# A change to a kernel

A Trainium2 kernel in raw Bass. Each change is traced through the code before it is run; then its result is given, and at the end why.

## The inputs

From the reference program:

~~~python
kernel_name = 'mk_xattn_ffn_d1_seqx_r4_db7af0'
~~~

The reference program's inputs, by name, type and shape:

~~~text
x: float32 [8, 256, 256]
ctx_1024: float32 [8, 77, 256]
itok_BxS_0_1023: int32 [8, 256]
itok_BxS2_0_2047: int32 [8, 77]
L0_xattn_q1_w: float32 [256, 256]
L0_xattn_q2_w: float32 [256, 256]
L0_xattn_kv1_w: float32 [512, 256]
L0_xattn_kv2_w: float32 [512, 256]
L0_xattn_proj_w: float32 [256, 256]
L0_xattn_proj_b: float32 [256]
L0_xattn_norm_w: float32 [256]
L0_xattn_lambda_1: float32 [1, 16, 1, 1]
L0_xattn_lambda_2: float32 [1, 16, 1, 1]
L0_ffn_gate_w: float32 [8, 256]
L0_ffn_gate_up_proj: float32 [8, 2048, 256]
L0_ffn_down_proj: float32 [8, 256, 1024]
~~~

## The kernel

This version passes the check below. Parts that the changes do not touch are left out, as marked.

~~~python
from contextlib import ExitStack
import numpy as np
import concourse.bass as bass
from concourse import mybir
F32 = mybir.dt.float32
BF16 = mybir.dt.bfloat16
F16 = mybir.dt.float16
I32 = mybir.dt.int32
U32 = mybir.dt.uint32
ALU = mybir.AluOpType
ACT = mybir.ActivationFunctionType
AX = mybir.AxisListType
P = 128
B, S, D = 8, 256, 256
SK = 77
H, HD = 16, 16
E, FF = 8, 1024
T = B * S
TT = T // P
TPB = S // P
KC = D // P
FC = FF // P
CAP = 512
SUB = CAP // P
NS = (2 * T + E * (CAP - 1)) // CAP
NTP = NS * SUB
CANDS = (288, 304, 320, 352, 384, 448, CAP)
NM = (T - 1) // CANDS[0]
SCALE = HD ** -0.5
VW = HD + 1
W1N, W2N = KC * 2 * FF, FC * D
EW = 2 * (W1N + W2N)
CH = 1024
NCH = (W1N + W2N) // CH
EARLY = 4
STG = 2
ATT = [*range(EARLY * NCH), E * NCH - 2, E * NCH - 1]
LATE = [(n, half * CH // 2) for n in range(EARLY * NCH, E * NCH - 2) for half in range(2)]
LSTG = 4
def moe_attention_kernel(nc, x, ctxT, wqT, wkT, wvT, projT, proj_b, norm_w, lam1, lam2, gateT, w1, w2, out):
    ctx = ExitStack()
    with ctx:
        def sb(name, shape, dt):
            return ctx.enter_context(nc.sbuf_tensor(name, shape, dt))
        def sem(name):
            return ctx.enter_context(nc.semaphore(name))
        WE = sb("WE", [P, E, EW], BF16)
        FB = sb("FB", [P, 26624 // 2], BF16)
# ... lines 49 to 53 left out
        def carver(flat, limit):
            at = [0]
            def take(n, dt=F32, parts=P):
                size = n * (2 if dt in (BF16, F16) else 4) // 2
                size += size % 2
                v = flat[0:parts, at[0]:at[0] + size]
                at[0] += size
                assert at[0] <= limit, (at[0], limit)
                return v if dt == BF16 else v.bitcast(dt)
            return take
# ... lines 64 to 70 left out
        VWP = H * VW + 16
# ... lines 72 to 90 left out
        bn = big(TPB * 2 * 6).rearrange("p (w t n) -> p w t n", w=2, t=TPB)
        mv = big(TPB * 2 * 2).rearrange("p (w t n) -> p w t n", w=2, t=TPB)
        veps = big(TPB * 3).rearrange("p (w t) -> p w t", w=3)
        rstd = big(TPB * 3).rearrange("p (w t) -> p w t", w=3)
        sumsq = big(TPB)
# ... lines 96 to 98 left out
        negh = big(2)
# ... lines 100 to 104 left out
        after = carver(tail, 2 * W1N)
        o_b = after(TPB * D).rearrange("p (t n) -> p t n", t=TPB)
        oT, x2T, sq_junk = after(KC * P), after(KC * P), after(D)
# ... lines 108 to 153 left out
        bank = [ctx.enter_context(nc.psum_tensor(f"bank{i}", [P, 512], F32)) for i in range(8)]
        sc_bank, st_bank, v_bank, ot_bank = bank[0:2], bank[2:4], bank[4:6], bank[4]
        A5, A6, A7 = bank[5], bank[6], bank[7]
        up_bank, y_bank, in_bank, turn_bank = [bank[0:2], bank[2:4]], bank[4:6], bank[6], bank[7]
        QROWS = 3 * HD + 2
        qd = [nc.dram_tensor(f"q_parts{p}", [2, QROWS, H, S], BF16, kind="Internal").ap() for p in range(2)]
        kd = nc.dram_tensor("k_parts", [2, 3 * HD, H, B * SK], BF16, kind="Internal").ap()
        xs = nc.dram_tensor("x_parts", [T + SUB * P, 2 * D], BF16, kind="Internal").ap()
        wd = nc.dram_tensor("w_parts", [P, 2 * W2N], BF16, kind="Internal").ap()
        const_ready = sem("const_ready")
        ctx_in = sem("ctx_in")
        kvw_in = sem("kvw_in")
# ... lines 166 to 171 left out
        kl_ready = sem("kl_ready")
        kd_out = sem("kd_out")
        v_mm = sem("v_mm")
        v_ready = sem("v_ready")
        setup_dve = sem("setup_dve")
        xa_in = sem("xa_in")
        ln1_stats = sem("ln1_stats")
        ln1_var = sem("ln1_var")
        ln1_rstd = sem("ln1_rstd")
        xn_ready = sem("xn_ready")
        xt_mm = sem("xt_mm")
        xnT_ready = sem("xnT_ready")
        q_mm = sem("q_mm")
# ... lines 185 to 198 left out
        o_ready = sem("o_ready")
        ss_ready = sem("ss_ready")
        rms_var = sem("rms_var")
        rms_ready = sem("rms_ready")
        otr_mm = sem("otr_mm")
        oT_ready = sem("oT_ready")
        pj_mm = sem("pj_mm")
        xd_in = sem("xd_in")
        xm1_ready = sem("xm1_ready")
        xm_ready = sem("xm_ready")
        ln2_stats = sem("ln2_stats")
        ln2_var = sem("ln2_var")
        ln2_rstd = sem("ln2_rstd")
        x2_ready = sem("x2_ready")
        x2h_ready = sem("x2h_ready")
        x2l_ready = sem("x2l_ready")
        x2t_mm = sem("x2t_mm")
        x2T_ready = sem("x2T_ready")
        lg_mm = sem("lg_mm")
        lg_ready = sem("lg_ready")
# ... lines 219 to 248 left out
        late_in = [sem(f"late_in{p}") for p in range(LSTG)]
        late_hi = sem("late_hi")
        late_lo = sem("late_lo")
        y_out = [sem(f"y_out{p}") for p in range(2)]
        xg_in = [sem(f"xg_in{p}") for p in range(2)]
        block = ctx.enter_context(nc.Block())
        STEPS = {0: [("XT", 0)], 1: [("SC", 0), ("SC", 1)], 2: [("Q", 0)], 3: [("Q", 1), ("DT", 0)], 4: [("SC", 2), ("SC", 3)],
                 5: [("OT", 0), ("DT", 1), ("SC", 4)], 6: [("PJ", 0), ("SC", 5), ("SC", 6)], 7: [("OT", 1), ("SC", 7)],
                 8: [("PJ", 1), ("SC", 8), ("SC", 9)], 9: [("X2", 0), ("SC", 10), ("SC", 11), ("QI", 0)], 10: [("MT", 0), ("LG", 0)],
                 11: [("X2", 1)], 12: [("LG", 1), ("LS", 0)], 13: [("LN", 0)], 15: [("QI", 1)]}
        at_heads = [(b, h) for b in range(B) for h in ((1, 6, 11, 14) if b in (3, 5) else (1, 6, 11))]
        WAT = {bh: n for n, bh in enumerate(at_heads)}
        AHEAD = {"LS": 3, "LN": 3, "XT": 2, "Q": 2, "QI": 2, "SC": 1, "MT": 1}
        def steps(b, h):
            for kind, i in STEPS.get(h, []):
                bb = b + AHEAD.get(kind, -1)
                if 0 <= bb < B and (bb >= AHEAD.get(kind, 0)):
                    yield kind, i, bb
        def group_at(b, h):
            n = H * b + h - 5
            return divmod(n // 4, 4) if n >= 0 and n % 4 == 0 and n < H * B else None
        def score_group(g):
            u, t = g // 2, g % 2
            return t, range(3 * u, min(3 * u + 3, H))
        def piece(n):
            e, c = n // NCH, n % NCH
            if c < W1N // CH:
                return w1[e, :, c * CH:(c + 1) * CH], c * CH, W1N
            c -= W1N // CH
            return w2[e, :, c * CH:(c + 1) * CH], 2 * W1N + c * CH, W2N
        def parts(n):
            _, o, apart = piece(ATT[n])
            if n >= EARLY * NCH:
                return split[n % 2][:, 0, :], split[n % 2][:, 1, :]
            e = n // NCH
            return WE[:, e, o:o + CH], WE[:, e, o + apart:o + apart + CH]
        def late_parts(j):
            n, at = LATE[j]
            _, o, apart = piece(n)
            return [WE[:, n // NCH, x + at:x + at + CH // 2] for x in (o, o + apart)]
        @block.sync
        def _(sp):
            def load_x(b):
                if 2 * b > 0:
                    sp.wait_ge(xn_ready, 2 * b)
                sp.dma_start(xa, x[b * S:(b + 1) * S, :].rearrange("(t p) n -> p t n", p=P)).then_inc(xa_in, 16)
# ... lines 295 to 308 left out
            def load_piece(n):
                if n >= STG:
                    sp.wait_ge(w_lo, n - STG + 1)
                sp.dma_start(stage[n % STG], piece(ATT[n])[0]).then_inc(stage_in[n % STG], 16)
            def park_piece(n):
                sp.wait_ge(w_lo, n + 1)
                for i in range(2):
                    o = i * W2N + (n - EARLY * NCH) * CH
                    sp.dma_start(wd[:, o:o + CH], split[n % 2][:, i, :]).then_inc(split_out, 16)
            def load_late(j):
                n, at = LATE[j]
                if j >= LSTG:
                    sp.wait_ge(late_lo, j - LSTG + 1)
                sp.dma_start(late_stage[j % LSTG], piece(n)[0][:, at:at + CH // 2]).then_inc(late_in[j % LSTG], 16)
            for n in range(STG):
                load_piece(n)
            sp.wait_ge(const_ready, 6)
            zrow = kst[0].rearrange("p h n -> p (h n)")
            for i in range(SUB):
                sp.dma_start(xs[T + i * P:T + (i + 1) * P, :], zrow[:, 0:2 * D]).then_inc(pads_out, 16)
                sp.dma_start(out[T + i * P:T + (i + 1) * P, :], zrow[:, 0:2 * D].bitcast(F32)).then_inc(pads_out, 16)
            for p in range(2):
                for a in range(2):
                    sp.dma_start(qd[p][a, 3 * HD:QROWS, :, :].rearrange("r h q -> r (h q)"),
                                 qst[0][0:2].rearrange("p h q -> p (h q)")).then_inc(zq_out, 16)
            def stack_out(dst, r, parts, a, done):
                rows = dst[a, r * HD:(r + 1) * HD].rearrange("d (j half) n -> j d (half n)", half=2)
                src = parts[:, 2 * a:2 * a + 2, :].rearrange("p m n -> p (m n)")
                sp.dma_start(rows, src).then_inc(done, 16)
            sp.wait_ge(kl_ready, 4)
            for a in range(2):
                for r, part in ((0, kh), (1, kl), (2, kh)):
                    stack_out(kd, r, part, a, kd_out)
            def queries_out(b, a):
                if b >= 2:
                    for half in range(2):
                        sp.wait_ge(qst_in[b % 2][half], 32 * (b // 2))
                sp.wait_ge(qh_ready, 2 * b + a + 1)
                stack_out(qd[b % 2], 0, qh, a, qd_out)
                stack_out(qd[b % 2], 1, qh, a, qd_out)
                sp.wait_ge(ql_ready, 2 * b + a + 1)
                stack_out(qd[b % 2], 2, ql, a, qd_out)
            def queries_in(b, half):
                heads = slice(half * H // 2, (half + 1) * H // 2)
                if b >= 2:
                    sp.wait_ge(st_mm, H * (b - 2) + (half + 1) * H // 2)
                for a in range(2):
                    sp.dma_start(kst[b % 2][64 * a:64 * a + 3 * HD, heads, a * SK:(a + 1) * SK],
                                 kd[a, :, heads, b * SK:(b + 1) * SK]).then_inc(kst_in[b % 2][half], 16)
                sp.wait_ge(qd_out, 96 * (b + 1))
                for a in range(2):
                    sp.dma_start(qst[b % 2][64 * a:64 * a + QROWS, heads, :], qd[b % 2][a, :, heads, :]).then_inc(qst_in[b % 2][half], 16)
            def shifts(b):
                sp.wait_ge(mT_ready, b + 1)
                for a in range(2):
                    sp.dma_start(qst[b % 2][64 * a + 48:64 * a + 50, :, :], mT[2 * H * a:2 * H * (a + 1), :]).then_inc(m_in, 16)
            for a in range(2):
                queries_out(0, a)
            sp.wait_ge(kd_out, 16 * 6)
            sp.wait_ge(setup_dve, 4)
            sp.wait_ge(zq_out, 64)
            for half in range(2):
                queries_in(0, half)
            for a in range(2):
                queries_out(1, a)
            for half in range(2):
                queries_in(1, half)
            load_x(2)
            shifts(0)
            load_x(3)
            for b in range(B + 1):
                for h in range(H):
                    for kind, i, bb in steps(b, h):
                        if kind == "QI":
                            queries_in(bb, i)
                        if kind == "Q":
                            queries_out(bb, i)
                        if kind == "LN" and bb + 1 < B:
                            load_x(bb + 1)
                        if kind == "MT":
                            shifts(bb)
                        if kind == "DT" and i == 0:
                            if bb >= 1:
                                if 2 * bb > 0:
                                    sp.wait_ge(xm1_ready, 2 * bb)
                            sp.dma_start(xd, x[bb * S:(bb + 1) * S, :].rearrange("(t p) n -> p t n", p=P)).then_inc(xd_in, 16)
                        if kind == "X2":
                            r = bb * S + i * P
                            sp.wait_ge(xm_ready, 2 * bb + i + 1)
                            sp.dma_start(out[r:r + P, :], xmid[:, i, :]).then_inc(xm_out[i], 16)
                        if kind == "LG":
                            r = bb * S + i * P
                            sp.wait_ge(x2l_ready, 2 * bb + i + 1)
                            sp.dma_start(xs[r:r + P, :], x2s[:, i].rearrange("p s n -> p (s n)")).then_inc(x2_out[i], 16)
                    if (b, h - 1) in WAT:
                        n = WAT[(b, h - 1)]
                        if n + STG < len(ATT):
                            load_piece(n + STG)
                        if n >= EARLY * NCH:
                            park_piece(n)
            for j in range(len(LATE)):
                load_late(j)
            sp.wait_ge(split_out, 64)
            sp.wait_ge(late_lo, len(LATE))
            sp.dma_start(WE[:, E - 1, 2 * W1N:EW], wd).then_inc(parked_in, 16)
        @block.gpsimd
        def _(pool):
            pool_count = [0]
            def step(ins, n=pool_count):
                ins.then_inc(pool_step, 1)
                n[0] += 1
                pool.wait_ge(pool_step, n[0])
            step(nc.gpsimd.memset(identf[:, :], 0.0))
            nc.gpsimd.affine_select(out=identf[:, :], in_=identf[:, :], compare_op=ALU.not_equal, fill=1.0, base=0,
                                    pattern=[[-1, P]], channel_multiplier=1).then_inc(const_ready, 1)
            nc.gpsimd.memset(negh, -0.5).then_inc(const_ready, 1)
            def lo_part(n):
                hi, lo = parts(n)
                pool.wait_ge(w_hi, n + 1)
                nc.gpsimd.tensor_tensor(lo, stage[n % STG], hi, ALU.subtract).then_inc(w_lo, 1)
            def routing_constants():
                pool.wait_ge(v_ready, B)
                pool.wait_ge(kd_out, 16 * 6)
                step(nc.gpsimd.memset(r_ones, 1.0))
                nc.gpsimd.iota(r_rank, [[0, TT], [-1, E]], base=E, channel_multiplier=0, allow_small_or_imprecise_dtypes=True).then_inc(rconst_ready, 1)
                nc.gpsimd.iota(r_iota, [[1, P]], base=0, channel_multiplier=0, allow_small_or_imprecise_dtypes=True).then_inc(rconst_ready, 1)
                nc.gpsimd.iota(r_tok, [[P, TT]], base=0, channel_multiplier=1, allow_small_or_imprecise_dtypes=True).then_inc(rconst_ready, 1)
                nc.gpsimd.iota(r_pad.rearrange("p (s i) -> p s i", i=SUB), [[0, NS], [P, SUB]], base=T, channel_multiplier=1, allow_small_or_imprecise_dtypes=True).then_inc(rconst_ready, 1)
                nc.gpsimd.affine_select(out=r_before, in_=r_ones, compare_op=ALU.is_gt, fill=0.0, base=0,
                                        pattern=[[1, P]], channel_multiplier=-1).then_inc(rconst_ready, 1)
                for j, size in enumerate(CANDS):
                    nc.gpsimd.iota(r_multiple[:, j, :], [[size, NM]], base=size, channel_multiplier=0, allow_small_or_imprecise_dtypes=True).then_inc(rconst_ready, 1)
                nc.gpsimd.memset(r_one8, 1.0).then_inc(rconst_ready, 1)
                step(nc.gpsimd.memset(r_reset.rearrange("p e t -> p (e t)"), 1.0))
                nc.gpsimd.memset(r_reset[:, :, 0:1], 0.0).then_inc(rconst_ready, 1)
            def power(w, t0, n, src, src_sem, count, mul, var_sem, done):
                pool.wait_ge(src_sem, count)
                eps = 1e-6 if w == 2 else 1e-5
                nc.gpsimd.tensor_scalar(veps[:, w, t0:t0 + n], src, mul, eps, ALU.mult, ALU.add).then_inc(var_sem, 1)
                return eps
            def rsqrt(w, t, src, src_sem, var_sem, done, k):
                power(w, t, 1, src, src_sem, k + 1, 1.0 / D if w == 2 else 1.0, var_sem, done)
                pool.wait_ge(var_sem, k + 1)
                nc.gpsimd.tensor_tensor(rstd[:, w, t:t + 1], veps[:, w, t:t + 1], negh[:, 0:1], ALU.pow).then_inc(done, 1)
            def ln1(b):
                for t in range(TPB):
                    rsqrt(0, t, mv[:, 0, t, 1:2], ln1_stats, ln1_var, ln1_rstd, TPB * b + t)
            ln1(0)
            ln1(1)
            ln1(2)
            for b in range(B + 1):
                if b == 1:
                    routing_constants()
                for h in range(H):
                    for kind, i, bb in steps(b, h):
                        if kind == "LS":
                            ln1(bb)
                        if kind == "OT":
                            rsqrt(2, i, sumsq[:, i:i + 1], ss_ready, rms_var, rms_ready, TPB * bb + i)
                        if kind == "PJ":
                            rsqrt(1, i, mv[:, 1, i, 1:2], ln2_stats, ln2_var, ln2_rstd, TPB * bb + i)
                    if (b, h) in WAT:
                        lo_part(WAT[(b, h)])
            for i in range(TPB):
                pool.wait_ge(xm_out[i], 16 * B)
                pool.wait_ge(x2_out[i], 16 * B)
            pool.wait_ge(idx_ready, 1)
            def gather(c):
                if c >= 2:
                    pool.wait_ge(xgt_mm, c - 1)
                pool.indirect_dma_start(out=xg[c % 2], out_offset=None, in_=xs,
                                        in_offset=bass.IndirectOffsetOnAxis(ap=slot_tok[:, c:c + 1].bitcast(U32), axis=0),
                                        ).then_inc(xg_in[c % 2], 16)
            def scatter(c):
                pool.wait_ge(y_ready, c + 1)
                if c >= SUB and c % SUB == 0:
                    for p in range(2):
                        pool.wait_ge(y_out[p], 8 * c)
                pool.indirect_dma_start(out=out, out_offset=bass.IndirectOffsetOnAxis(ap=slot_tok[:, c:c + 1].bitcast(U32), axis=0),
                                        in_=y_sb[c % 2], in_offset=None, compute_op=ALU.add).then_inc(y_out[c % 2], 16)
            for c in range(SUB + 2):
                gather(c)
# ... lines 491 to 505 left out
            for p in range(2):
                pool.wait_ge(y_out[p], 8 * NTP)
        @block.scalar
        def _(act):
            for m in range(4):
                act.wait_ge(kv_mm, m + 1)
                for n in range(2):
                    w = B * SK // 2
                    nc.scalar.activation(kh[:, m, n * w:(n + 1) * w], bank[2 * (m % 2) + n][:, 0:w], ACT.Copy, scale=SCALE).then_inc(kh_ready, 1)
            def hi_part(n):
                act.wait_ge(stage_in[n % STG], 16 * (n // STG + 1))
                if n == EARLY * NCH:
                    act.wait_ge(v_ready, B)
                    act.wait_ge(kd_out, 16 * 6)
                nc.scalar.activation(parts(n)[0], stage[n % STG], ACT.Copy).then_inc(w_hi, 1)
            def xnT_copy(b):
                act.wait_ge(xt_mm, b + 1)
                if 2 * b > 0:
                    act.wait_ge(q_mm, 2 * b)
                nc.scalar.activation(xnT.rearrange("p k n -> p (k n)"), A6[:, :], ACT.Copy).then_inc(xnT_ready, 1)
            def q_hi(b, a):
                act.wait_ge(q_mm, 2 * b + a + 1)
                if 96 * b > 0:
                    act.wait_ge(qd_out, 96 * b)
                nc.scalar.activation(qh[:, 2 * a:2 * a + 2, :].rearrange("p m n -> p (m n)"), (A6, A7)[a][:, :], ACT.Copy).then_inc(qh_ready, 1)
            def mt_copy(b):
                act.wait_ge(mt_mm, b + 1)
                if 32 * b > 0:
                    act.wait_ge(m_in, 32 * b)
                nc.scalar.activation(mT[0:64, :], A6[0:64, 0:S // 2].bitcast(BF16), ACT.Copy).then_inc(mT_ready, 1)
            def exp(b, h):
                n = b * H + h
                act.wait_ge(st_mm, n + 1)
                if n >= 8:
                    act.wait_ge(pv_mm, 4 * (n // 4 - 1))
                nc.scalar.activation(pr[n % 8][0:SK, :], st_bank[h % 2][0:SK, :], ACT.Exp).then_inc(p_ready, 1)
            def ots_copy(b, g):
                act.wait_ge(pv_mm, H * b + 4 * g + 4)
                if TPB * b > 0:
                    act.wait_ge(dt_mm, TPB * b)
                nc.scalar.activation(ots[:, g, :], ot_bank[:, :], ACT.Copy).then_inc(ots_ready, 1)
            for b in range(2):
                xnT_copy(b)
# ... lines 549 to 553 left out
            for b in range(B + 1):
                for h in range(H):
# ... lines 556 to 559 left out
                    for kind, i, bb in steps(b, h):
                        n = TPB * bb + i
                        if kind == "XT":
                            xnT_copy(bb)
                        if kind == "Q":
                            q_hi(bb, i)
                        if kind == "MT":
                            mt_copy(bb)
                        if kind == "OT":
                            act.wait_ge(o_ready, n + 1)
                            if n > 0:
                                act.wait_ge(ss_ready, n)
                            nc.scalar.activation(sq_junk, o_sb[:, i, :], ACT.Square, accum_out=sumsq[:, i:i + 1]).then_inc(ss_ready, 1)
                            act.wait_ge(otr_mm, n + 1)
                            if n > 0:
                                act.wait_ge(pj_mm, n)
                            nc.scalar.activation(oT, A7[:, 0:KC * P], ACT.Copy).then_inc(oT_ready, 1)
                        if kind == "X2":
                            act.wait_ge(x2_ready, n + 1)
                            if 16 * bb > 0:
                                act.wait_ge(x2_out[i], 16 * bb)
                            nc.scalar.activation(x2s[:, i, 0, :], x2[:, i, :], ACT.Copy).then_inc(x2h_ready, 1)
                            act.wait_ge(x2t_mm, n + 1)
                            if n > 0:
                                act.wait_ge(lg_mm, n)
                            nc.scalar.activation(x2T, A7[:, 0:KC * P], ACT.Copy).then_inc(x2T_ready, 1)
                    if (b, h) in WAT:
                        hi_part(WAT[(b, h)])
            act.wait_ge(route_d, 1)
            nc.scalar.activation(r_exp, r_diff, ACT.Exp).then_inc(route_a, 1)
            def xgT_copy(s, half):
                act.wait_ge(xgt_mm, SUB * s + 2 * half + 2)
                if s >= 2:
                    act.wait_ge(g_mm, FC * (s - 1))
                nc.scalar.activation(xgT[s % 2][:, :, 2 * half * P:2 * (half + 1) * P].rearrange("p c (i n) -> p i c n", i=2),
                                     in_bank[:, :].bitcast(BF16).rearrange("p (i c n) -> p i c n", i=2, c=4), ACT.Copy).then_inc(xgT_ready, 1)
            def silu(k):
                act.wait_ge(g_mm, k + 1)
                if k >= 2:
                    act.wait_ge(lo_ready, k - 1)
                nc.scalar.activation(hid[k % 2], up_bank[k % 2][0][:, :], ACT.Silu).then_inc(sil_ready, 1)
            def hidden_hi(k):
                act.wait_ge(h_ready, k + 1)
                if k >= 3:
                    act.wait_ge(d_mm, k - 2)
                nc.scalar.activation(hT[k % 3][:, 0, :], hid[k % 2], ACT.Copy).then_inc(hi_ready, 1)
            def yT_copy(s):
                act.wait_ge(d_mm, FC * (s + 1))
                if s > 0:
                    act.wait_ge(yt_mm, 2 * s)
                for kc in range(KC):
                    nc.scalar.activation(yT[:, kc, :], y_bank[kc][:, :], ACT.Copy).then_inc(yT_ready, 1)
            def late_hi_part(j):
                act.wait_ge(late_in[j % LSTG], 16 * (j // LSTG + 1))
                nc.scalar.activation(late_parts(j)[0], late_stage[j % LSTG], ACT.Copy).then_inc(late_hi, 1)
            act.wait_ge(idx_ready, 1)
            xgT_copy(0, 0)
# ... lines 617 to 632 left out
        def _(dve):
            count = [0]
            def step(ins):
                count[0] += 1
                ins.then_inc(dve_step, 1)
                dve.wait_ge(dve_step, count[0])
            def ln1_stats_of(b):
                dve.wait_ge(xa_in, 16 * (b + 1))
                for t in range(TPB):
                    if b > 0:
                        dve.wait_ge(xn_ready, TPB * b)
                    step(nc.vector.bn_stats(bn[:, 0, t, :], xa[:, t, :]))
                    nc.vector.bn_aggr(mv[:, 0, t, :], bn[:, 0, t, :]).then_inc(ln1_stats, 1)
            def ln1_norm(b):
                for t in range(TPB):
                    dve.wait_ge(ln1_rstd, TPB * b + t + 1)
                    if b > 0:
                        dve.wait_ge(xt_mm, b)
                    nc.vector.tensor_scalar(xn[:, t, :], xa[:, t, :], mv[:, 0, t, 0:1], rstd[:, 0, t:t + 1],
                                            ALU.subtract, ALU.mult).then_inc(xn_ready, 1)
            for p in range(2):
                step(nc.vector.memset(kst[p].rearrange("p h n -> p (h n)").bitcast(F32), 0.0))
                nc.vector.memset(qst[p].rearrange("p h q -> p (h q)").bitcast(F32), 0.0).then_inc(const_ready, 1)
            nc.vector.memset(vp[:, :, 0:H * VW].rearrange("p b (h d) -> p b h d", h=H)[:, :, :, HD], 1.0).then_inc(const_ready, 1)
            nc.vector.memset(vp[:, :, H * VW:VWP], 1.0).then_inc(const_ready, 1)
            ln1_stats_of(0)
            ln1_norm(0)
# ... lines 660 to 664 left out
            for k in range(KC):
                nc.vector.tensor_scalar(pj_sb[:, k, :], pj_sb[:, k, :], normw[:, k:k + 1], None, ALU.mult).then_inc(setup_dve, 1)
            step(nc.vector.tensor_tensor(lams[:, 2, :], lams[:, 1, :], lams[:, 0, :], ALU.subtract))
            step(nc.vector.tensor_scalar(lams[:, 2, :], lams[:, 2, :], -0.1, None, ALU.add))
# ... lines 669 to 676 left out
            def q_lo(b, a):
                dve.wait_ge(qh_ready, 2 * b + a + 1)
                m = slice(2 * a, 2 * a + 2)
                nc.vector.tensor_tensor(ql[:, m, :].rearrange("p m n -> p (m n)"), (A6, A7)[a][:, :], qh[:, m, :].rearrange("p m n -> p (m n)"),
                                        ALU.subtract).then_inc(ql_ready, 1)
            def maxima(b, g):
                t, heads = score_group(g)
                k = len(heads)
                dve.wait_ge(sc_mm, 12 * b + g + 1)
                nc.vector.tensor_reduce(mx[:, t, heads[0]:heads[0] + k, :].rearrange("p h a -> p (h a)"),
                                        sc_bank[g % 2][:, 0:2 * SK * k].rearrange("p (n k) -> p n k", k=SK), AX.X, ALU.max).then_inc(mx_ready, 1)
            def negate(b):
                dve.wait_ge(mx_ready, 12 * (b + 1))
                if b > 0:
                    dve.wait_ge(mt_mm, b)
                for t in range(TPB):
                    src = mx[:, t].rearrange("p h a -> p a h")
                    step(nc.vector.tensor_scalar(mneg[:, t, :, 0], src, -1.0, None, ALU.mult))
                    nc.vector.scalar_tensor_tensor(out=mneg[:, t, :, 1], in0=src, scalar=-1.0, in1=mneg[:, t, :, 0],
                                                   op0=ALU.mult, op1=ALU.subtract).then_inc(mneg_ready, 1)
# ... lines 697 to 711 left out
            for b in range(B + 1):
                for h in range(H):
                    for kind, i, bb in steps(b, h):
                        n = TPB * bb + i
                        if kind == "LS":
                            ln1_stats_of(bb)
                        if kind == "LN":
                            ln1_norm(bb)
                        if kind == "Q":
                            q_lo(bb, i)
                        if kind == "SC":
                            maxima(bb, i)
                        if kind == "MT":
                            negate(bb)
                        if kind == "DT":
                            dve.wait_ge(dt_mm, n + 1)
                            u = [A[:, :].rearrange("p (h d) -> p h d", h=H) for A in (A5, A6)]
                            step(nc.vector.reciprocal(rc[:, 0, :], u[0][:, :, HD]))
                            step(nc.vector.reciprocal(rc[:, 1, :], u[1][:, :, HD]))
# ... lines 731 to 733 left out
                            for a, dst in ((0, o_sb), (1, o_b)):
                                step(nc.vector.tensor_tensor(dst[:, i, :].rearrange("p (h d) -> p h d", h=H), u[a][:, :, 0:HD],
                                                             rc[:, a, :].unsqueeze(2).broadcast_to([P, H, HD]), ALU.mult))
                            nc.vector.tensor_tensor(o_sb[:, i, :], o_sb[:, i, :], o_b[:, i, :], ALU.add).then_inc(o_ready, 1)
                        if kind == "PJ":
                            dve.wait_ge(pj_mm, n + 1)
                            dve.wait_ge(rms_ready, n + 1)
                            dve.wait_ge(xd_in, 16 * (bb + 1))
                            if 16 * bb > 0:
                                dve.wait_ge(xm_out[i], 16 * bb)
                            nc.vector.scalar_tensor_tensor(out=xmid[:, i, :], in0=A7[:, 0:D], scalar=rstd[:, 2, i:i + 1], in1=xd[:, i, :],
                                                           op0=ALU.mult, op1=ALU.add).then_inc(xm1_ready, 1)
                            dve.wait_ge(xm1_ready, n + 1)
                            nc.vector.tensor_tensor(xmid[:, i, :], xmid[:, i, :], bias_bc, ALU.add).then_inc(xm_ready, 1)
                            dve.wait_ge(xm_ready, n + 1)
                            step(nc.vector.bn_stats(bn[:, 1, i, :], xmid[:, i, :]))
                            nc.vector.bn_aggr(mv[:, 1, i, :], bn[:, 1, i, :]).then_inc(ln2_stats, 1)
                        if kind == "X2":
                            dve.wait_ge(ln2_rstd, n + 1)
                            if n - 1 > 0:
                                dve.wait_ge(x2t_mm, n - 1)
                            nc.vector.tensor_scalar(x2[:, i, :], xmid[:, i, :], mv[:, 1, i, 0:1], rstd[:, 1, i:i + 1],
                                                    ALU.subtract, ALU.mult).then_inc(x2_ready, 1)
                            dve.wait_ge(x2h_ready, n + 1)
                            nc.vector.tensor_tensor(x2s[:, i, 1, :], x2[:, i, :], x2s[:, i, 0, :], ALU.subtract).then_inc(x2l_ready, 1)
                        if kind == "LG":
                            dve.wait_ge(lg_mm, n + 1)
                            nc.vector.tensor_copy(logits[:, n, :], A7[:, 0:E]).then_inc(lg_ready, 1)
            def bc(v, n):
                return v.unsqueeze(2).broadcast_to([P, v.shape[1], n])
            dve.wait_ge(lg_ready, TT)
            dve.wait_ge(rconst_ready, 7 + len(CANDS))
            prev = logits
            for c, m in ((0, r_m1), (1, r_m2)):
# ... lines 768 to 774 left out
                if c == 0:
                    step(nc.vector.scalar_tensor_tensor(out=r_two, in0=r_oh[0], scalar=-3.0e38, in1=logits, op0=ALU.mult, op1=ALU.add))
                    prev = r_two
            nc.vector.tensor_tensor(r_mask.rearrange("p e t -> p t e"), r_oh[0], r_oh[1], ALU.add).then_inc(route_m, 1)
            dve.wait_ge(route_a, 1)
            step(nc.vector.tensor_scalar(r_w[:, 0:TT], r_exp, 1.0, None, ALU.add))
# ... lines 781 to 790 left out
            J = len(CANDS)
# ... lines 792 to 821 left out
            J = 2 * TT
# ... lines 823 to 851 left out
            step(nc.vector.tensor_tensor(slot_tok[:, :], r_free, r_tab[:, 1, :], ALU.add))
            nc.vector.tensor_tensor(slot_w[:, :], r_tab[:, 2, :], r_tab[:, 3, :], ALU.add).then_inc(idx_ready, 1)
            def hidden(k):
                dve.wait_ge(sil_ready, k + 1)
                nc.vector.tensor_tensor(hid[k % 2], hid[k % 2], up_bank[k % 2][1][:, :], ALU.mult).then_inc(h_ready, 1)
            def hidden_lo(k):
                dve.wait_ge(hi_ready, k + 1)
                nc.vector.tensor_tensor(hT[k % 3][:, 1, :], hid[k % 2], hT[k % 3][:, 0, :], ALU.subtract).then_inc(lo_ready, 1)
            def result(s, half):
                dve.wait_ge(yt_mm, 2 * s + half + 1)
                for i in range(2):
                    c = SUB * s + 2 * half + i
                    if c >= 2:
                        dve.wait_ge(y_out[c % 2], 16 * (c // 2))
                    nc.vector.tensor_scalar(y_sb[c % 2], turn_bank[:, i * D:(i + 1) * D], slot_w[:, c:c + 1], None, ALU.mult).then_inc(y_ready, 1)
            def late_lo_part(j):
                dve.wait_ge(late_hi, j + 1)
                hi, lo = late_parts(j)
                nc.vector.tensor_tensor(lo, late_stage[j % LSTG], hi, ALU.subtract).then_inc(late_lo, 1)
# ... lines 871 to 884 left out
        def _(pe):
            taken = {5: None, 6: None, 7: None}
            def bank_for(n, sem_name, value):
                if taken[n]:
                    pe.wait_ge(*taken[n])
                taken[n] = (sem_name, value)
                return bank[n]
            pe.wait_ge(kvw_in, 16 * 2 * KC)
            pe.wait_ge(ctx_in, 16 * KC)
# ... lines 894 to 896 left out
                    pe.wait_ge(kl_ready, m - 1)
                for n in range(2):
                    for k in range(KC):
                        ins = nc.tensor.matmul(bank[2 * (m % 2) + n][:, 0:w], wk_sb[:, k, m * P:(m + 1) * P], ctx_sb[:, k, n * w:(n + 1) * w],
                                               start=(k == 0), stop=(k == KC - 1))
                ins.then_inc(kv_mm, 1)
            pe.wait_ge(const_ready, 6)
            def transposed_x(b):
                pe.wait_ge(xn_ready, TPB * (b + 1))
                A = bank_for(6, xnT_ready, b + 1)
                for k in range(KC):
                    for t in range(TPB):
                        ins = nc.tensor.transpose(A[:, k * S + t * P:k * S + (t + 1) * P], xn[:, t, k * P:(k + 1) * P], identf[:, :])
                ins.then_inc(xt_mm, 1)
            def queries(b, a):
                pe.wait_ge(wq_in, 16 * KC)
                pe.wait_ge(xnT_ready, b + 1)
                A = bank_for(6 + a, ql_ready, 2 * b + a + 1)
                for half in range(2):
                    m = 2 * a + half
                    for k in range(KC):
                        ins = nc.tensor.matmul(A[:, half * S:(half + 1) * S], wq_sb[:, k, m * P:(m + 1) * P], xnT[:, k, :],
                                               start=(k == 0), stop=(k == KC - 1))
                ins.then_inc(q_mm, 1)
# ... lines 921 to 933 left out
            def transposed_max(b):
                pe.wait_ge(mneg_ready, TPB * (b + 1))
                A = bank_for(6, mT_ready, b + 1)
                for t in range(TPB):
                    ins = nc.tensor.transpose(A[0:64, t * 64:(t + 1) * 64].bitcast(BF16), mneg[:, t].rearrange("p a s h -> p (a s h)"), ident[:, :])
                ins.then_inc(mt_mm, 1)
            def scores(b, h):
                n = H * b + h
                if h == 0:
                    pe.wait_ge(m_in, 32 * (b + 1))
                if n - 1 > 0:
                    pe.wait_ge(p_ready, n - 1)
                for a in range(2):
                    ins = nc.tensor.matmul(st_bank[h % 2][0:SK, a * S:(a + 1) * S], kst[b % 2][:, h, a * SK:(a + 1) * SK], qst[b % 2][:, h, :],
                                           start=True, stop=True)
                ins.then_inc(st_mm, 1)
            def weighted_values(b, g):
                n = 4 * b + g
                if n == 0:
                    pe.wait_ge(v_ready, B)
                if n > 0:
                    pe.wait_ge(ots_ready, n)
                pe.wait_ge(p_ready, 4 * n + 4)
                for i in range(4):
                    h = 4 * g + i
                    nc.tensor.matmul(ot_bank[32 * i:32 * i + 32, :], vp[0:SK, b, h * VW:h * VW + 32], pr[(4 * n + i) % 8][0:SK, :],
                                     start=True, stop=True).then_inc(pv_mm, 1)
            def heads_to_tokens(n, i):
                pe.wait_ge(ots_ready, 4 * (n // TPB) + 4)
                for a in range(2):
                    A = bank_for(5 + a, o_ready, n + 1)
                    for g in range(4):
                        c = a * S + i * P
                        ins = nc.tensor.transpose(A[:, g * P:(g + 1) * P], ots[:, g, c:c + P], identf[:, :])
                ins.then_inc(dt_mm, 1)
            def turned(src, src_sem, n, done, taken_by):
                pe.wait_ge(src_sem, n + 1)
                A = bank_for(7, taken_by, n + 1)
                for k in range(KC):
                    ins = nc.tensor.transpose(A[:, k * P:(k + 1) * P], src[:, k * P:(k + 1) * P], identf[:, :])
                ins.then_inc(done, 1)
            def product(src, src_sem, n, weights, width, done, taken_by):
                pe.wait_ge(src_sem, n + 1)
                A = bank_for(7, taken_by, n + 1)
                for k in range(KC):
                    ins = nc.tensor.matmul(A[:, 0:width], src[:, k * P:(k + 1) * P], weights[:, k, :], start=(k == 0), stop=(k == KC - 1))
                ins.then_inc(done, 1)
            transposed_x(0)
            queries(0, 0)
# ... lines 983 to 1036 left out
            def turned_rows(s, half):
                if 2 * s + half > 0:
                    pe.wait_ge(xgT_ready, 2 * s + half)
                for i in range(2):
                    pe.wait_ge(xg_in[i], 16 * (2 * s + half + 1))
                    A = in_bank[:, 256 * i:256 * (i + 1)].bitcast(BF16)
                    for c in range(4):
                        ins = nc.tensor.transpose(A[:, c * P:(c + 1) * P], xg[i][:, c * P:(c + 1) * P], ident[:, :])
                    ins.then_inc(xgt_mm, 1)
            clamped = "the vector engine bounds the table by min and max before it stores it"
            def slot_table():
                _, v = nc.values_load_multi_w_load_instructions(slot_at[0:1, :], engines=[pe.engine], min_val=0, max_val=(E - 1) * EW,
                                                                skip_runtime_bounds_check_because=clamped)
                return v[0:NS], [nc.s_assert_within(n, 1, CAP, skip_runtime_bounds_check_because=clamped) for n in v[NS:2 * NS]]
            def set_length(s):
                pe.move_shape([long[s % 2]], [[(1, length[s])]])
# ... lines 1053 to 1084 left out
            def turned_result(s, half):
                pe.wait_ge(yT_ready, KC * (s + 1))
                if 2 * s + half > 0:
                    pe.wait_ge(y_ready, 2 * (2 * s + half))
                for i in range(2):
                    r = (2 * half + i) * P
                    for kc in range(KC):
                        ins = nc.tensor.transpose(turn_bank[:, i * D + kc * P:i * D + (kc + 1) * P], yT[:, kc, r:r + P], identf[:, :])
                ins.then_inc(yt_mm, 1)
# ... lines 1094 to 1117 left out
_SHAPES = {"x": (T, D), "ctxT": (D, B * SK), "wqT": (D, 2 * D), "wkT": (D, 2 * D), "wvT": (D, D), "projT": (D, D),
           "proj_b": (D,), "norm_w": (D, 1), "lam1": (H,), "lam2": (H,), "gateT": (D, E), "w1": (E, P, W1N), "w2": (E, P, W2N)}
def kernel(**inputs):
# ... lines 1121 to 1125 left out
    def by_half(w1, w2):
        return np.stack([w1, w2]).reshape(2, H // 2, 2, HD, D).transpose(4, 0, 2, 1, 3).reshape(D, 2 * D)
# ... lines 1128 to 1143 left out
    args = [nc.dram_tensor(n, shape, F32, kind="ExternalInput").ap() for n, shape in _SHAPES.items()]
    out = nc.dram_tensor("out", (T + SUB * P, D), F32, kind="ExternalOutput").ap()
# ... lines 1146 to 1149 left out
~~~

## The check

Each version is built for the chip and then run in the instruction-level simulator with its race detector on. The run must end, and the outputs must be finite and agree with the reference within bounds. A version can fail by a data race, a semaphore race, a deadlock, NaN or inf, wrong values, a read of memory that it has not written, or a refusal by the build. The simulator fills memory that was never written with NaN and refuses most reads of bytes that still belong to an earlier tile. The race detector takes semaphore waits and drains, with what follows from them, as order. Queue order serves between TensorE's matmuls and transposes, except in the row-tile case below; on another engine it does not order a compute instruction's write after an earlier compute instruction's read, whatever the distance. It also counts as data races, when nothing orders them, two engines on one PSUM bank and 32-partition quadrant, reads included; two matmuls from different row tiles of one tiling mode into one bank and quadrant; and two Pool instructions in which different Q7 cores both read or both write the same 16 partitions, the cores being counted from each operand's start partition. A wait on an engine's compute instruction covers its earlier compute instructions. Most reads of SBUF or PSUM bytes last written under another tensor's name are refused, padding included.

## Change 1, to the kernel above

~~~diff
--- before.py
+++ after.py
@@ -175,7 +175,6 @@
         v_ready = sem("v_ready")
         setup_dve = sem("setup_dve")
         xa_in = sem("xa_in")
-        ln1_stats = sem("ln1_stats")
         ln1_var = sem("ln1_var")
         ln1_rstd = sem("ln1_rstd")
         xn_ready = sem("xn_ready")
@@ -206,7 +205,6 @@
         xd_in = sem("xd_in")
         xm1_ready = sem("xm1_ready")
         xm_ready = sem("xm_ready")
-        ln2_stats = sem("ln2_stats")
         ln2_var = sem("ln2_var")
         ln2_rstd = sem("ln2_rstd")
         x2_ready = sem("x2_ready")
@@ -252,18 +250,20 @@
         y_out = [sem(f"y_out{p}") for p in range(2)]
         xg_in = [sem(f"xg_in{p}") for p in range(2)]
         block = ctx.enter_context(nc.Block())
-        STEPS = {0: [("XT", 0)], 1: [("SC", 0), ("SC", 1)], 2: [("Q", 0)], 3: [("Q", 1), ("DT", 0)], 4: [("SC", 2), ("SC", 3)],
-                 5: [("OT", 0), ("DT", 1), ("SC", 4)], 6: [("PJ", 0), ("SC", 5), ("SC", 6)], 7: [("OT", 1), ("SC", 7)],
-                 8: [("PJ", 1), ("SC", 8), ("SC", 9)], 9: [("X2", 0), ("SC", 10), ("SC", 11), ("QI", 0)], 10: [("MT", 0), ("LG", 0)],
-                 11: [("X2", 1)], 12: [("LG", 1), ("LS", 0)], 13: [("LN", 0)], 15: [("QI", 1)]}
-        at_heads = [(b, h) for b in range(B) for h in ((1, 6, 11, 14) if b in (3, 5) else (1, 6, 11))]
+        STEPS = {0: [("XT", 0)], 1: [("SC", 0), ("SC", 1)], 2: [("Q", 0)], 3: [("Q", 1), ("QL", 0), ("DT", 0)], 4: [("SC", 2), ("QL", 1), ("DT", 1)],
+                 5: [("SC", 3), ("SC", 4)], 6: [("SC", 5), ("SC", 6)], 7: [("OT", 0), ("SC", 7)], 8: [("PJ", 0), ("OT", 1), ("SC", 8)],
+                 9: [("PJ", 1), ("N2", 0), ("SC", 9), ("QI", 0)], 10: [("SC", 10), ("SC", 11), ("N2", 1)], 11: [("MT", 0), ("X2", 0)],
+                 12: [("LG", 0), ("X2", 1), ("LS", 0)], 13: [("LG", 1), ("LN", 0)], 15: [("QI", 1)]}
+        at_heads = [(b, h) for b in range(B) for h in ((0, 2, 4, 14) if b in (3, 5) else (0, 2, 4))]
         WAT = {bh: n for n, bh in enumerate(at_heads)}
-        AHEAD = {"LS": 3, "LN": 3, "XT": 2, "Q": 2, "QI": 2, "SC": 1, "MT": 1}
+        AHEAD = {"LS": 3, "LN": 3, "XT": 2, "Q": 2, "QL": 2, "QI": 2, "SC": 1, "MT": 1}
         def steps(b, h):
             for kind, i in STEPS.get(h, []):
                 bb = b + AHEAD.get(kind, -1)
                 if 0 <= bb < B and (bb >= AHEAD.get(kind, 0)):
                     yield kind, i, bb
+        def before(b, h, by):
+            return divmod(H * b + h - by, H)
         def group_at(b, h):
             n = H * b + h - 5
             return divmod(n // 4, 4) if n >= 0 and n % 4 == 0 and n < H * B else None
@@ -346,6 +346,7 @@
                 sp.wait_ge(qh_ready, 2 * b + a + 1)
                 stack_out(qd[b % 2], 0, qh, a, qd_out)
                 stack_out(qd[b % 2], 1, qh, a, qd_out)
+            def queries_lo_out(b, a):
                 sp.wait_ge(ql_ready, 2 * b + a + 1)
                 stack_out(qd[b % 2], 2, ql, a, qd_out)
             def queries_in(b, half):
@@ -364,6 +365,7 @@
                     sp.dma_start(qst[b % 2][64 * a + 48:64 * a + 50, :, :], mT[2 * H * a:2 * H * (a + 1), :]).then_inc(m_in, 16)
             for a in range(2):
                 queries_out(0, a)
+                queries_lo_out(0, a)
             sp.wait_ge(kd_out, 16 * 6)
             sp.wait_ge(setup_dve, 4)
             sp.wait_ge(zq_out, 64)
@@ -371,6 +373,7 @@
                 queries_in(0, half)
             for a in range(2):
                 queries_out(1, a)
+                queries_lo_out(1, a)
             for half in range(2):
                 queries_in(1, half)
             load_x(2)
@@ -383,6 +386,8 @@
                             queries_in(bb, i)
                         if kind == "Q":
                             queries_out(bb, i)
+                        if kind == "QL":
+                            queries_lo_out(bb, i)
                         if kind == "LN" and bb + 1 < B:
                             load_x(bb + 1)
                         if kind == "MT":
@@ -400,8 +405,8 @@
                             r = bb * S + i * P
                             sp.wait_ge(x2l_ready, 2 * bb + i + 1)
                             sp.dma_start(xs[r:r + P, :], x2s[:, i].rearrange("p s n -> p (s n)")).then_inc(x2_out[i], 16)
-                    if (b, h - 1) in WAT:
-                        n = WAT[(b, h - 1)]
+                    if before(b, h, 4) in WAT:
+                        n = WAT[before(b, h, 4)]
                         if n + STG < len(ATT):
                             load_piece(n + STG)
                         if n >= EARLY * NCH:
@@ -441,18 +446,12 @@
                 nc.gpsimd.memset(r_one8, 1.0).then_inc(rconst_ready, 1)
                 step(nc.gpsimd.memset(r_reset.rearrange("p e t -> p (e t)"), 1.0))
                 nc.gpsimd.memset(r_reset[:, :, 0:1], 0.0).then_inc(rconst_ready, 1)
-            def power(w, t0, n, src, src_sem, count, mul, var_sem, done):
-                pool.wait_ge(src_sem, count)
-                eps = 1e-6 if w == 2 else 1e-5
-                nc.gpsimd.tensor_scalar(veps[:, w, t0:t0 + n], src, mul, eps, ALU.mult, ALU.add).then_inc(var_sem, 1)
-                return eps
-            def rsqrt(w, t, src, src_sem, var_sem, done, k):
-                power(w, t, 1, src, src_sem, k + 1, 1.0 / D if w == 2 else 1.0, var_sem, done)
-                pool.wait_ge(var_sem, k + 1)
+            def inverse_root(w, t, src_sem, k, done):
+                pool.wait_ge(src_sem, k + 1)
                 nc.gpsimd.tensor_tensor(rstd[:, w, t:t + 1], veps[:, w, t:t + 1], negh[:, 0:1], ALU.pow).then_inc(done, 1)
             def ln1(b):
                 for t in range(TPB):
-                    rsqrt(0, t, mv[:, 0, t, 1:2], ln1_stats, ln1_var, ln1_rstd, TPB * b + t)
+                    inverse_root(0, t, ln1_var, TPB * b + t, ln1_rstd)
             ln1(0)
             ln1(1)
             ln1(2)
@@ -464,9 +463,11 @@
                         if kind == "LS":
                             ln1(bb)
                         if kind == "OT":
-                            rsqrt(2, i, sumsq[:, i:i + 1], ss_ready, rms_var, rms_ready, TPB * bb + i)
+                            pool.wait_ge(ss_ready, TPB * bb + i + 1)
+                            nc.gpsimd.tensor_scalar(veps[:, 2, i:i + 1], sumsq[:, i:i + 1], 1.0 / D, 1e-6, ALU.mult, ALU.add).then_inc(rms_var, 1)
+                            inverse_root(2, i, rms_var, TPB * bb + i, rms_ready)
                         if kind == "PJ":
-                            rsqrt(1, i, mv[:, 1, i, 1:2], ln2_stats, ln2_var, ln2_rstd, TPB * bb + i)
+                            inverse_root(1, i, ln2_var, TPB * bb + i, ln2_rstd)
                     if (b, h) in WAT:
                         lo_part(WAT[(b, h)])
             for i in range(TPB):
@@ -573,7 +574,7 @@
                             act.wait_ge(otr_mm, n + 1)
                             if n > 0:
                                 act.wait_ge(pj_mm, n)
-                            nc.scalar.activation(oT, A7[:, 0:KC * P], ACT.Copy).then_inc(oT_ready, 1)
+                            nc.scalar.activation(oT, A5[:, 0:KC * P], ACT.Copy).then_inc(oT_ready, 1)
                         if kind == "X2":
                             act.wait_ge(x2_ready, n + 1)
                             if 16 * bb > 0:
@@ -582,7 +583,7 @@
                             act.wait_ge(x2t_mm, n + 1)
                             if n > 0:
                                 act.wait_ge(lg_mm, n)
-                            nc.scalar.activation(x2T, A7[:, 0:KC * P], ACT.Copy).then_inc(x2T_ready, 1)
+                            nc.scalar.activation(x2T, A5[:, 0:KC * P], ACT.Copy).then_inc(x2T_ready, 1)
                     if (b, h) in WAT:
                         hi_part(WAT[(b, h)])
             act.wait_ge(route_d, 1)
@@ -642,7 +643,8 @@
                     if b > 0:
                         dve.wait_ge(xn_ready, TPB * b)
                     step(nc.vector.bn_stats(bn[:, 0, t, :], xa[:, t, :]))
-                    nc.vector.bn_aggr(mv[:, 0, t, :], bn[:, 0, t, :]).then_inc(ln1_stats, 1)
+                    step(nc.vector.bn_aggr(mv[:, 0, t, :], bn[:, 0, t, :]))
+                    nc.vector.tensor_scalar(veps[:, 0, t:t + 1], mv[:, 0, t, 1:2], 1e-5, None, ALU.add).then_inc(ln1_var, 1)
             def ln1_norm(b):
                 for t in range(TPB):
                     dve.wait_ge(ln1_rstd, TPB * b + t + 1)
@@ -717,7 +719,7 @@
                             ln1_stats_of(bb)
                         if kind == "LN":
                             ln1_norm(bb)
-                        if kind == "Q":
+                        if kind == "QL":
                             q_lo(bb, i)
                         if kind == "SC":
                             maxima(bb, i)
@@ -747,13 +749,16 @@
                             nc.vector.tensor_tensor(xmid[:, i, :], xmid[:, i, :], bias_bc, ALU.add).then_inc(xm_ready, 1)
                             dve.wait_ge(xm_ready, n + 1)
                             step(nc.vector.bn_stats(bn[:, 1, i, :], xmid[:, i, :]))
-                            nc.vector.bn_aggr(mv[:, 1, i, :], bn[:, 1, i, :]).then_inc(ln2_stats, 1)
-                        if kind == "X2":
+                            step(nc.vector.bn_aggr(mv[:, 1, i, :], bn[:, 1, i, :]))
+                            nc.vector.tensor_scalar(veps[:, 1, i:i + 1], mv[:, 1, i, 1:2], 1e-5, None, ALU.add).then_inc(ln2_var, 1)
+                        if kind == "N2":
                             dve.wait_ge(ln2_rstd, n + 1)
-                            if n - 1 > 0:
-                                dve.wait_ge(x2t_mm, n - 1)
+                            if bb > 0:
+                                dve.wait_ge(x2t_mm, TPB * (bb - 1) + i + 1)
+                                dve.wait_ge(x2l_ready, TPB * (bb - 1) + i + 1)
                             nc.vector.tensor_scalar(x2[:, i, :], xmid[:, i, :], mv[:, 1, i, 0:1], rstd[:, 1, i:i + 1],
                                                     ALU.subtract, ALU.mult).then_inc(x2_ready, 1)
+                        if kind == "X2":
                             dve.wait_ge(x2h_ready, n + 1)
                             nc.vector.tensor_tensor(x2s[:, i, 1, :], x2[:, i, :], x2s[:, i, 0, :], ALU.subtract).then_inc(x2l_ready, 1)
                         if kind == "LG":
@@ -968,7 +973,7 @@
                 ins.then_inc(dt_mm, 1)
             def turned(src, src_sem, n, done, taken_by):
                 pe.wait_ge(src_sem, n + 1)
-                A = bank_for(7, taken_by, n + 1)
+                A = bank_for(5, taken_by, n + 1)
                 for k in range(KC):
                     ins = nc.tensor.transpose(A[:, k * P:(k + 1) * P], src[:, k * P:(k + 1) * P], identf[:, :])
                 ins.then_inc(done, 1)
~~~

### Trace

1. Hunks in order.
   - `ln1_stats` and `ln2_stats` are removed.
   - `STEPS` is rescheduled with new kinds QL and N2. `at_heads` becomes (0,2,4), plus 14 for b 3 and 5. `AHEAD` gains QL=2, and `before` is new.
   - SP: `queries_out` is split, with `queries_lo_out` taking `ql` and `qd_out`. Piece loads and parking follow the piece by four heads.
   - Pool: `inverse_root` reads `veps`; only w=2 is still written by Pool.
   - ACT: `oT` and `x2T` are copied from A5 instead of A7.
   - DVE: `veps` w=0 and w=1 are written there, incrementing `ln1_var` and `ln2_var`. `q_lo` moves to QL, and the x2 normalisation moves to N2.
   - PE: `turned` takes bank 5.
   Lines not printed: PE main loop (983-1036), ACT 556-559, the buffer layout, `down`, `kernel`, `scores_for_max`. The verdict takes the PE main loop to follow `STEPS`.

2. Piece count. NCH = (4096+2048)/1024 = 6, so `ATT` has 24+2 = 26 entries. `at_heads` has 8*3+2 = 26, so every piece has a place.

3. Can a load come too late for its own head?
   - Pieces 0 and 1 are loaded first. At SP (0,4), `before` gives (0,0), n=0, and piece 2 is loaded after `w_lo` 1. ACT needs it at the end of (0,4). At (0,6) n=1 loads piece 3 for (1,0); at (0,8) n=2 loads piece 4 for (1,2).
   - Middle: b=3 holds pieces 9,10,11,12. (3,6) loads 12 for (3,14), (3,8) loads 13 for (4,0), (4,2) loads 14 for (4,2), (4,4) loads 15 for (4,4).
   - Last: (7,4) loads 25 for (7,4), and (7,6) and (7,8) park 24 and 25. `split_out` reaches 4*16 = 64.
   The tight cases have SP and ACT at the same head. At (4,2), SP first waits for `qh_ready`, and ACT's `q_hi` stands in the steps before `hi_part`. At (b,4), for b up to 5, SP waits for `ql_ready`. DVE gives it at head 4 after `maxima` 2, whose matmul PE issues at head 4 and which needs nothing from `hi_part` of that head; `q_hi` of both halves was at heads 2 and 3. No cycle appears in the printed lines. Stage reuse is closed by `sp.wait_ge(w_lo, n - STG + 1)`, since the Pool subtract itself waited for `w_hi`.

4. Query split. The six DMAs per batch still add 96 to `qd_out`. All come before `queries_in(b+2)` at head 9, which waits `96 * (b + 1)` for its own batch. Is `ql` overwritten while a DMA reads it? `q_hi` waits `qd_out` at 96*b and `q_lo` waits for `qh_ready`, so the older DMAs have ended. `qd` reuse is guarded by the `qst_in` waits in `queries_out`, earlier on SP. The wait by `q_hi(b,1)` on 96*b follows the same wait in `q_hi(b,0)`, made before any batch-b DMA could be issued, so later increments cannot satisfy it wrongly.

5. PSUM during queries. `q_lo` reads A6 or A7 only after `q_hi` has finished with that bank. At head 3, `q_hi(bb,1)` is on A7 while `q_lo(bb,0)` is on A6, which are different banks. PE's DT 0 takes bank 6 at head 3 after `ql_ready` for a=0; DVE lists QL 0 before DT 0, so the wait can end. DT 1 at head 4 waits for `o_ready` of DT 0, which DVE gives at head 3.

6. Bank 5. The order is DT 0, DT 1, OT 0, OT 1, X2 0, X2 1. `heads_to_tokens` leaves `taken[5] = (o_ready, n+1)`, so OT 0's transposes wait until DVE has left A5. `taken_by` is passed through unchanged by the `turned` hunk; the callers are unseen, but the ACT copies increment `oT_ready` and `x2T_ready`, the matching names. ACT reads A5 after `otr_mm` or `x2t_mm`, and the next DT waits for `x2T_ready`. The first use against `v_bank` is closed by `pe.wait_ge(v_ready, B)` in `weighted_values`. Later `y_bank[1]` is bank 5: the last ACT read of it is the x2T copy with count 16, and the logits `product` waits on its source count before `down` can be issued on PE. Closed.

7. In the attention part, bank 7 now holds only queries a=1, the projection and the logits. PJ 0 waits for `ql_ready`, PJ 1 for the projection's reader, and the next query matmul for `lg_ready`. Each has one reader chain, so dropping the transposes leaves no gap.

8. OT/PJ order. `oT` is single. At head 8, PE has PJ 0 before OT 1, and ACT's OT 1 waits for `pj_mm` n. At head 9, PJ 1 needs `oT_ready` from ACT head 8. Pool at head 8 takes PJ 0 (`ln2_var` from DVE head 8, which needs `rms_ready` of head 7) and then OT 1 (`ss_ready` from ACT head 8). DVE's PJ 1 at head 9 then has its `rms_ready`. No cycle. Batch bb's `o_sb` is rewritten after `dt_mm`, a PE instruction later than the older `otr_mm` reads; the Square read is covered through `rms_ready`.

9. `veps` hand-over. DVE steps `bn_aggr`, then reads `mv` and writes `veps[:, 0, t]`: read-after-write closed by `step`. The immediate add is a legal fp32 SBUF operation, and its size is one column. Can DVE rewrite it while Pool's pow reads? `ln1_stats_of(b)` waits for `xn_ready` 2b, and `ln1_norm(b-1)` had waited for `ln1_rstd`, so the pow is over. For b=1, t=0 that is `ln1_rstd` 2. The wait also covers older reads of `mv`. In the other direction, Pool's new `rstd` write follows `ln1_var`, which follows those norms. For w=1, N2's wait on `ln2_rstd` precedes the next PJ. `rstd[:, 1, i]` was read before `x2_ready`; DVE later waits for `x2h_ready`, and the next `ln2_var` comes after. For w=2 Pool writes, waits for `rms_var`, then reads. Closed.

10. N2. x2[:, i] of batch bb overwrites bb-1. Its readers are PE, ACT and DVE's subtract. The `x2t_mm` wait at 2(bb-1)+i+1 covers PE, `x2l_ready` covers the subtract, and the subtract had waited for `x2h_ready`, covering ACT. `xmid` is rewritten only in the next batch's PJ, after `x2h_ready` and the `xm_out` wait. N2 0 at head 9 needs Pool's head 8, N2 1 at head 10 needs Pool's head 9.

11. X2, LG, LS. At head 12, PE does LG 0 before X2 1, which satisfies ACT's `lg_mm` n before it overwrites `x2T`. SP's LG waits only for `x2l_ready`. LS at head 12 has its `xa` from the load one batch before (`load_x(3)` for b=0), and `ln1_norm` at head 13 asks `xt_mm` b+3, given by XT at head 0.

12. MT at head 11 follows SC 11 at head 10, so `mx_ready` 12(b+1) is reachable. The next batch's `maxima` rewrites `mx` after `sc_mm`, a later PE instruction than `transposed_max`, which waited for `mneg_ready`. `shifts` at SP head 11 comes before the next batch's head 0 needs `m_in`.

13. Weighing. No fault was found in the printed lines. The riskiest new access is bank 5 shared by DVE's DT reads and ACT's copies; `if taken[n]: pe.wait_ge(*taken[n])` closes it. Next is DVE's rewrite of `veps`, closed by the `ln1_rstd` and `ln2_rstd` waits. What remains uncertain is memory overlays in the layout not printed and the PE loop. The forecast is a pass.

Verdict before the run: it passes the check (chance of passing: 87 in 100).

### Result

The version failed with a data race.

~~~text
RaceCondition: Single-core race (core 0)
READ(WE) without proper synchronization with prior op WRITE(WE) which is Pool instruction #8, but this READ is only synchronized with Pool instructions through #5.
Prior Instruction I-556 :  PL Memset out=[dt.float32@WE_set+41264:[[49152, 128], [1, 2]]] mode=Const constant=3204448256  update:S[const_ready]++1
Current Instruction I-558 :  PL TensorTensor wait:S[ln1_var]>=1 out=[dt.float32@WE_set+41174:[[49152, 128], [1, 1]]] in=[dt.float32@WE_set+41168:[[49152, 128], [1, 1]], dt.float32@WE_set+41264:[[49152, 128], [1, 1]]] op=AluOpType.pow  update:S[ln1_rstd]++1
~~~

## Trying a fix

The prior write is Pool's `nc.gpsimd.memset(negh, -0.5)`: I-556, constant 3204448256, which is 0xBF000000 or -0.5. The read is the third operand of `inverse_root`, `negh[:, 0:1]`, in the pow I-558, both at 41264. The pow waits only for `ln1_var` 1. Before the change, Pool's own `tensor_scalar` in `power` incremented `ln1_var`, so that wait also covered the memset ahead of it. Change 1 moves the increment to DVE's `veps` write, and DVE waits for nothing that follows the memset. Pool's last wait on itself is the `pool_step` one after the `identf` memset. A repair must order the memset before the first pow. One wait for `const_ready` 6 ahead of `ln1(0)` serves every later pow; w=1 has the same slip, while w=2 keeps a Pool-made `rms_var`.

~~~diff
--- before.py
+++ after.py
@@ -453,4 +453,5 @@
                 for t in range(TPB):
                     inverse_root(0, t, ln1_var, TPB * b + t, ln1_rstd)
+            pool.wait_ge(const_ready, 6)
             ln1(0)
             ln1(1)
~~~

Printed lines increment `const_ready` six times: two on Pool and four on DVE. A count of 6 therefore includes the `negh` memset. DVE's four memset increments come before its first `ln1_stats_of(0)` and wait for nothing from Pool, so no cycle arises. The other reads and rewrites of `veps`, `rstd` and `mv` have closed chains. What remains is a second fault hidden behind this early one, in the new schedule, in bank 5 or in left-out lines. Chance of passing: 84 in 100.

The patched version passed the check.

The run confirms that one wait for `const_ready` 6 ahead of `ln1(0)` cures the race; the patched version was not run on a chip. DVE's four counts were already covered by `ln1_var`, so the only new order is on Pool's two, and none of change 1 is given up. That a count of 6 includes the `negh` memset also rests on no left-out line incrementing `const_ready`. "w=1 has the same slip" is false: the first w=1 pow, in batch loop 1, follows the `step` wait in `routing_constants()`.

## Why change 1 failed

The rule that decides the case is the check's own: a wait on an engine's compute instruction covers its earlier compute instructions. In the passing kernel `rsqrt` ran `pool.wait_ge(var_sem, k + 1)` on a semaphore that Pool itself incremented, and this protected the constant without naming it.

Whether a chip is harmed is not settled. Both accesses start at the same partition, so each Q7 core reads only what it wrote, while the Trainium skill's stale-read measurement is for different cores.

The trace in hindsight. Step 9 went wrong. It traced `veps`, `mv` and `rstd` through the hand-over and wrote "Closed" without following the pow's other input, `negh[:, 0:1]`. Step 1 had already dropped it with "`inverse_root` reads `veps`". The trace did not ask what the old wait on Pool's own increment had also covered.

The printed code showed the gap: the memset ends in `.then_inc(const_ready, 1)`, no printed Pool line waited for `const_ready`, and `ln1(0)` is the first user of `negh`. The patched version supplies that wait.

The recounts in steps 2 and 3 hold: 26 pieces, 26 places, `split_out` 64. Step 3's tight cases, (4,2) and (b,4), omitted one: piece 21, loaded and used at (6,2). Step 13 named bank 5 as the riskiest access, but the message names the read of `negh`.

To carry over. When a producer moves to another engine and its semaphore moves with it, list every operand of the remaining consumer, constants included, and check which of them had been ordered only by the consumer engine's wait on its own earlier instruction.
